# A change to a kernel

A Trainium2 kernel in raw Bass. Each change is traced through the code before it is run; then its result is given, and at the end why.

## The inputs

The reference program's inputs, by name, type and shape:

~~~text
x: float32 [16, 256, 256]
ctx_1024: float32 [16, 256, 256]
L0_xattn_Wq: float32 [256, 256]
L0_xattn_bq: float32 [256]
L0_xattn_Wk: float32 [256, 256]
L0_xattn_bk: float32 [256]
L0_xattn_Wv: float32 [256, 256]
L0_xattn_bv: float32 [256]
L0_xattn_Wo: float32 [256, 256]
L0_xattn_bo: float32 [256]
L0_ffn_w_gate: float32 [704, 256]
L0_ffn_w_up: float32 [704, 256]
L0_ffn_w_down: float32 [256, 704]
L1_ffn_router_weight: float32 [256, 8]
L1_ffn_w1: float32 [8, 256, 704]
L1_ffn_w2: float32 [8, 352, 256]
~~~

## The kernel

This version passes the check below. Parts that the changes do not touch are left out, as marked.

~~~python
from contextlib import ExitStack
import numpy as np
import concourse.bass as bass
from concourse import mybir
F32 = mybir.dt.float32
BF16 = mybir.dt.bfloat16
I32 = mybir.dt.int32
ALU = mybir.AluOpType
ACT = mybir.ActivationFunctionType
X = mybir.AxisListType.X
P = 128
B, S, D = 16, 256, 256
CH = D // P
TT = S // P
# ... lines 15 to 19 left out
TOP_LAGS = 5
HEADS, HD = 16, 16
WINDOW = 128
EXPERTS, EF = 8, 352
# ... lines 24 to 30 left out
JOBS = 71
ROWS = EXPERTS * NT + EXPERTS
# ... lines 33 to 43 stand in the diff
    def psum(name, shape, dt=F32):
        return ctx.enter_context(nc.psum_tensor(name, shape, dt))
# ... lines 46 to 52 stand in the diff
        cols = sb("cols", [P, 3, CH])
        borow = sb("borow", [1, D])
# ... lines 55 to 61 left out
        with nc.Block() as block:
            @block.sync
            def _(sp):
                for j, m in enumerate(("Wq", "Wk", "Wv", "Wo")):
                    sp.dma_start(mats[:, j], w[m].rearrange("(c p) i -> p c i", p=P)).then_inc(loaded, 16)
                for j, m in enumerate(("bq", "bk", "bv")):
# ... lines 68 to 78 stand in the diff
                nc.gpsimd.memset(k.zeros[:], 0.0).then_inc(ids, 1)
                pool.wait_ge(ids, 2)
# ... lines 81 to 91 left out
                nc.gpsimd.tensor_copy(k.identb[:], k.ident[:]).then_inc(ids, 1)
# ... lines 93 to 107 left out
            def _(dve):
# ... lines 109 to 134 left out
            def _(pe):
# ... lines 136 to 157 left out
                        nc.tensor.matmul(ps[:, 3, i * D:(i + 1) * D], mats[:, 2, m, i * P:(i + 1) * P], woT[:, m],
                                         start=(m == 0), stop=(m == CH - 1))
# ... lines 160 to 182 stand in the diff
        w_amax, w_scale, w_inv = (sb("a_w_" + n, [P, GU + DN]) for n in ("amax", "scale", "inv"))
        w_val, w_unit, w_tmp = (sb("a_w_" + n, [P, GU + DN, BLK]) for n in ("val", "unit", "tmp"))
        gu_groups = k.gu[:].rearrange("p j c (g k) -> p (j c g) k", k=BLK)
        dn_groups = k.dn[:].rearrange("p c (g k) -> p (c g) k", k=BLK)
# ... lines 187 to 229 stand in the diff
                    sp.dma_start(k_parts[:, p * P:(p + 1) * P, bass.ds(i * (TT * S), TT * S)].rearrange("s e c -> e s c"),
                                 kp[:, p].rearrange("p s h t -> p s (h t)")).then_inc(st_k[p], 16)
                def store_out(n, i, p):
# ... lines 233 to 264 stand in the diff
                def rest(n, p):
                    pool.wait_ge(k_hi, n + 1)
                    pool.sem_inc(taken, 1)
                    nc.gpsimd.tensor_tensor(ckres[:, p], ck[:, p], kp[:, p, 0], ALU.subtract).then_inc(k_rest, 1)
                def low(n, p):
                    pool.wait_ge(k_mid, n + 1)
                    pool.sem_inc(taken, 1)
                    nc.gpsimd.tensor_tensor(kp[:, p, 2], ckres[:, p], kp[:, p, 1], ALU.subtract).then_inc(k_low, 1)
                def settle_weights(i):
# ... lines 274 to 276 left out
                    pool.drain()
                    for part, at in weight_parts(i):
# ... lines 279 to 285 stand in the diff
                        low(i * 2 + p, p)
                    settle_weights(i)
            @block.scalar
            def _(act):
                def key_high(n, i, p):
                    act.wait_ge(ld_k[p], i * 16 + 16)
# ... lines 292 to 310 stand in the diff
                        m = nc.scalar.activation(xnT[:, p, c], ps_x[:, c], ACT.Copy, accum_out=k.xsum[:, c, bass.ds(n, 1)])
                    m.then_inc(xT_out, 1)
                def step(i, p, n):
                    key_high(n, i, p)
                    if ahead(n, 1):
                        transposed(n + 1, (p + 1) % 2)
# ... lines 317 to 324 stand in the diff
            def _(dve):
                def variance(i, p, n):
                    load(dve, ld_x, i, p)
                    for t in range(TT):
                        nc.vector.bn_stats(stats[:, t], xt[:, p % 2, t])
                    dve.drain()
# ... lines 331 to 343 stand in the diff
                    for part, at in weight_parts(i):
                        nc.vector.tensor_reduce(w_amax[:, at], part, X, ALU.max, apply_absolute_value=True)
# ... lines 346 to 355 left out
                def stretch_weights():
# ... lines 357 to 361 left out
                    nc.vector.tensor_tensor(w_tmp[:], w_val[:], w_unit[:], ALU.add).then_inc(w_stretched, 1)
                def step(i, p, n):
                    dve.wait_ge(g_done, n + 1)
                    dve.wait_ge(y_done, n + 1)
                    for c in range(CH):
                        m = nc.vector.tensor_scalar(g[:, c], ps_g[:, c], k.kbias[:, c:c + 1], None, ALU.add)
                    m.then_inc(g_out, 1)
                    if ahead(n, 2):
                        variance(i, p + 2, n + 2)
                    if p == 0:
# ... lines 372 to 409 stand in the diff
                            m = nc.tensor.transpose(ps_x[:, c, t * P:(t + 1) * P], xn[:, p % 2, t, c * P:(c + 1) * P], k.ident[:])
                    m.then_inc(xT_done, 1)
                def step(i, p, n):
                    pe.wait_ge(xT_out, n + 1)
                    pe.wait_ge(g_out, n + 1)
                    for m_ in range(CH):
                        for c in range(CH):
# ... lines 417 to 452 stand in the diff
        peak = sb("l_peak", [B, 1])
        total = sb("l_total", [B, 1])
# ... lines 455 to 461 stand in the diff
        lag_ready, pe_done, mean_ready, sel_ready, z_ready, e_ready, w_ready, stored, w_turned, w_out = (
            sem("l_" + n) for n in ("lag", "pe", "mean", "sel", "z", "e", "w", "stored", "w_turned", "w_out"))
        CHUNKS = 3 * CH
        with nc.Block() as block:
# ... lines 466 to 472 stand in the diff
                for n in range(2):
                    load_weights(sp, k, mix_rows, n, n)
            @block.gpsimd
            def _(pool):
# ... lines 477 to 479 left out
            def _(pe):
                def turn_weights(first, end):
                    for r in range(first, end):
# ... lines 483 to 485 left out
                        for f in range(FCH):
                            n = min(P, FF - f * P)
                            if which < 2:
                                m = nc.tensor.transpose(flat[:, f * P:f * P + n], k.gu[0:n, which, f, c * P:(c + 1) * P],
                                                        k.ident[0:n, 0:n])
                            else:
# ... lines 492 to 503 stand in the diff
                pe.wait_ge(mean_ready, 1)
                nc.tensor.matmul(ps_a[:, 0:S], k.ones[0:B, 0:1], mean[:], start=True, stop=True).then_inc(pe_done, 1)
                turn_weights(1, 4)
                pe.wait_ge(sel_ready, 1)
                nc.tensor.matmul(ps_b[:, 0:S], k.ones[0:1, 0:B], sel[:], start=True, stop=True).then_inc(pe_done, 1)
                turn_weights(4, CHUNKS)
            @block.scalar
            def _(act):
                def weights_out(first, end):
                    for r in range(first, end):
                        act.wait_ge(w_turned, r + 1)
                        which, c = divmod(r, CH)
                        if which < 2:
                            nc.scalar.activation(k.guT[:, c, which * FF:(which + 1) * FF], ps_w[:, r % 2, 0:FF], ACT.Copy).then_inc(w_out, 1)
                        else:
                            src = ps_w[:, r % 2, 0:FCH * P].rearrange("p (f h) -> p f h", f=FCH)
                            nc.scalar.activation(k.dnT[:, 0:FCH - 1, c * P:(c + 1) * P], src[:, 0:FCH - 1], ACT.Copy)
                            nc.scalar.activation(k.dnT[0:P // 2, FCH - 1, c * P:(c + 1) * P], src[0:P // 2, FCH - 1],
                                                 ACT.Copy).then_inc(w_out, 1)
                weights_out(0, 4)
                act.wait_ge(z_ready, 1)
                nc.scalar.activation(e[:], z[:], ACT.Exp, bias=peak[:], accum_out=total[:]).then_inc(e_ready, 1)
                weights_out(4, CHUNKS)
            @block.vector
            def _(dve):
                dve.wait_ge(pe_done, 1)
                nc.vector.tensor_scalar(mean[:], ps_m[:, 0:S], 1.0 / D, None, ALU.mult).then_inc(mean_ready, 1)
# ... lines 531 to 536 left out
                dve.drain()
# ... lines 538 to 547 stand in the diff
                dve.drain()
                nc.vector.tensor_tensor(z[:], z[:], mask[:], ALU.add)
                dve.drain()
                nc.vector.tensor_reduce(peak[:], z[:], X, ALU.max, negate=True).then_inc(z_ready, 1)
# ... lines 552 to 558 left out
def quant_head(nc, dve, src, groups, amax, scale, inv, val, unit):
    n = src.shape[0]
    nc.vector.tensor_reduce(amax, src, X, ALU.max, apply_absolute_value=True)
# ... lines 562 to 566 left out
    nc.vector.scalar_tensor_tensor(out=val, in0=src, scalar=TIES_DOWN, in1=inv.unsqueeze(2).to_broadcast([n, groups, BLK]),
                                   op0=ALU.mult, op1=ALU.mult)
    dve.drain()
# ... lines 570 to 586 stand in the diff
        moments = sb("b_moments", [P, TT, 2])
        spread = sb("b_spread", [P, TT])
        rstd = sb("b_rstd", [P, 2, TT])
        shift = sb("b_shift", [P, 2, TT])
        xn = sb("b_xn", [P, 2, TT, D])
# ... lines 592 to 608 left out
        ps_m = psum("b_ps_m", [P, 512])
        ps_o = ps_m[:].rearrange("p (t d) -> p t d", t=TT)
        ps_x = ps_m[:].rearrange("p (t c k) -> p t c k", t=TT, c=CH)
        (mix_done, x1_ready, var_ready, rstd_ready, shift_ready, xn_ready, x_stretched, xq_ready, xt_done, qT_ready) = (
            sem("b_" + n) for n in ("mix_done", "x1", "var", "rstd", "shift", "xn", "stretched", "xq", "xt_done", "qT"))
        (gate_done, h_done, silu_done, h_free, stretched, hq_ready, t_done, t_out, d_done, x2_ready) = (
            sem("f_" + n) for n in ("gate", "h_done", "silu", "h_free", "stretched", "hq", "t_done", "t_out",
# ... lines 616 to 620 left out
        xr = lambda n: k.xr[:, bass.ds(n * TT, TT)]
        row = lambda m: k.xr[:, bass.ds(m, 1)].rearrange("p t d -> p (t d)")
        def has(index, limit):
            return not isinstance(index, int) or 0 <= index < limit
        def steps(eng, step):
            for n in range(-3, 1):
                step(n, n // 2, n % 2)
            with eng.Fori(0, (B - 4) // 2) as i:
                step(i * 2 + 1, i, 1)
                step(i * 2 + 2, i + 1, 0)
            for n in range(B - 3, B):
                step(n, n // 2, n % 2)
        with nc.Block() as block:
            @block.sync
# ... lines 635 to 641 stand in the diff
                sp.wait_ge(blanks, 2)
                for q in range(2):
                    rows = table[q * (ROWS // 2) * P:(q + 1) * (ROWS // 2) * P].rearrange("(p a t) o -> p a (t o)", p=ROWS // 4, t=P)
                    sp.dma_start(rows, unused[:].rearrange("p t o -> p (t o)").unsqueeze(1).to_broadcast([ROWS // 4, 2, P * LINE])).then_inc(k.blanked, 16)
                sp.dma_start(x3n[B * S:B * S + P], blank[:]).then_inc(k.blanked, 16)
# ... lines 647 to 652 left out
            def _(pool):
                def rstd_of(n, p):
                    pool.wait_ge(var_ready, n + 1)
# ... lines 656 to 659 left out
                    nc.gpsimd.tensor_tensor(rstd[:, p], spread[:], k.neghalf[:, 0:TT], ALU.pow).then_inc(rstd_ready, 1)
# ... lines 661 to 676 left out
                def step(n, i, p):
                    if has(n + 2, B):
                        settle_x(n + 2)
                    if has(2 * n + 2, NT):
                        settle(2 * n + 2, 0)
                    if has(n + 3, B):
                        rstd_of(n + 3, 1 - p)
                    if has(2 * n + 3, NT):
                        settle(2 * n + 3, 1)
# ... lines 686 to 689 left out
            def _(act):
                def normed(n, p):
                    act.wait_ge(shift_ready, n + 1)
                    after(act, x_stretched, n - 1)
                    for t in range(TT):
                        m = nc.scalar.activation(xn[:, p, t], row(n * TT + t), ACT.Identity, bias=shift[:, p, t:t + 1],
                                                 scale=rstd[:, p, t:t + 1])
                    m.then_inc(xn_ready, 1)
                def turned(n, p):
                    act.wait_ge(xt_done, n + 1)
                    after(act, h_done, 2 * n - 2)
                    nc.scalar.activation(qT[:, p], ps_x, ACT.Copy).then_inc(qT_ready, 1)
                def hidden_turned(m):
# ... lines 703 to 705 left out
                    nc.scalar.activation(hqT[0:P // 2, FCH - 1], bank(FCH - 1)[0:P // 2], ACT.Copy).then_inc(t_out, 1)
# ... lines 707 to 710 left out
                def step(n, i, p):
                    if has(2 * n, NT):
                        hidden_turned(2 * n)
                    if has(2 * n + 3, NT):
                        silu(2 * n + 3, 1)
                    if has(n + 2, B):
                        turned(n + 2, p)
                    if has(2 * n + 1, NT):
                        hidden_turned(2 * n + 1)
                    if has(2 * n + 4, NT):
                        silu(2 * n + 4, 0)
                    if has(n + 3, B):
                        normed(n + 3, 1 - p)
                steps(act, step)
# ... lines 725 to 731 stand in the diff
                    for t in range(TT):
                        nc.vector.bn_stats(stats[:, t:t + 1].rearrange("p t s -> p (t s)"), row(n * TT + t))
# ... lines 734 to 736 left out
                    m.then_inc(var_ready, 1)
                def shift_of(n, p):
                    dve.wait_ge(rstd_ready, n + 1)
                    nc.vector.scalar_tensor_tensor(out=shift[:, p], in0=moments[:, :, 0], scalar=-1.0, in1=rstd[:, p],
                                                   op0=ALU.mult, op1=ALU.mult).then_inc(shift_ready, 1)
                def quant_x(n, p):
                    dve.wait_ge(xn_ready, n + 1)
# ... lines 744 to 746 left out
                    nc.vector.tensor_tensor(x_tmp[:], x_val[:], x_unit[:], ALU.add).then_inc(x_stretched, 1)
                def hidden(m, q):
                    dve.wait_ge(silu_done, m + 1)
                    dve.wait_ge(h_done, m + 1)
                    nc.vector.tensor_tensor(h[:].rearrange("p (a n) -> p a n", a=2), sg[:, q], ps_h[:, 2:4, 0:HALF],
                                            ALU.mult).then_inc(h_free, 1)
# ... lines 753 to 766 left out
                def step(n, i, p):
                    if has(2 * n + 2, NT):
                        quant_h(2 * n + 2, 0)
                    if has(2 * n - 1, NT):
                        finish(2 * n - 1)
                    if has(2 * n + 3, NT):
                        hidden(2 * n + 3, 1)
                    if has(n + 3, B):
                        add(n + 3, i + 1, p + 1)
                    if has(2 * n + 3, NT):
                        quant_h(2 * n + 3, 1)
                    if has(n + 3, B):
                        shift_of(n + 3, 1 - p)
                    if has(2 * n, NT):
                        finish(2 * n)
                    if has(2 * n + 4, NT):
                        hidden(2 * n + 4, 0)
                    if has(n + 3, B):
                        quant_x(n + 3, 1 - p)
                steps(dve, step)
                finish(NT - 1)
                dve.drain()
# ... lines 789 to 800 stand in the diff
                    pe.wait_ge(xq_ready, n + 1)
                    pe.wait_ge(x1_ready, min(n + 2, B) if isinstance(n, int) else n + 2)
# ... lines 803 to 825 left out
                def down(m):
# ... lines 827 to 832 left out
                def step(n, i, p):
                    if has(2 * n, NT):
                        h_turn(2 * n, 0)
                    if has(2 * n + 3, NT):
                        hidden(2 * n + 3, n + 1, 1 - p, 1)
                    if has(n + 3, B):
                        mixed(n + 3, i + 1, p + 1)
                    if has(2 * n, NT):
                        down(2 * n)
                    if has(n + 2, B):
                        x_turn(n + 2)
                    if has(2 * n + 1, NT):
                        h_turn(2 * n + 1, 1)
                    if has(2 * n + 4, NT):
                        hidden(2 * n + 4, n + 2, p, 0)
                    if has(2 * n + 1, NT):
                        down(2 * n + 1)
                steps(pe, step)
def after(eng, sem, value):
    if not isinstance(value, int) or value > 0:
        eng.wait_ge(sem, value)
def stage_window_attention(nc, k, ctx_in, k_parts, q_parts, w1, w2, router, x3n, table, out):
# ... lines 855 to 864 left out
    with ExitStack() as ctx:
        sb, psum, sem = allocators(nc, ctx)
# ... lines 867 to 883 left out
        moments = sb("c_moments", [P, TT, 2])
# ... lines 885 to 900 left out
        ps_o = psum("c_ps_o", [P, 4, S])
        ps_m = psum("c_ps_m", [P, 2, 512])
# ... lines 903 to 923 left out
        seen = k.seen
# ... lines 925 to 930 left out
        def steps(eng, step):
            for n in range(7):
                step(n, n // 2, n % 2)
            with eng.Fori(0, (B - LEAD - 7) // 2) as i:
                step(i * 2 + 7, i + 3, 1)
                step(i * 2 + 8, i + 4, 0)
            for n in range(B - LEAD, B):
                step(n, n // 2, n % 2)
# ... lines 939 to 971 left out
        def sp_store_prob(sp, j, ready, t0, t1):
            sp.wait_ge(p_ready, ready)
            sp.sem_inc(seen, 1)
            rows = x3n[bass.ds(j * (2 * S) + t0 * P, (t1 - t0) * P), D:WIDE]
# ... lines 976 to 1001 left out
        with nc.Block() as block:
            @block.sync
            def _(sp):
# ... lines 1005 to 1488 left out
            def pe_rank(pe, ready, bank, t0, t1):
# ... lines 1490 to 1493 left out
                nc.tensor.matmul(rank, k.ones[:], k.count[:, t0:t1].rearrange("p t e -> p (t e)"), start=False, stop=True,
                                 skip_group_check=True).then_inc(ranked, 1)
            @block.tensor
            def _(pe):
# ... lines 1498 to 1559 left out
                nc.tensor.matmul(ps_s[:, 1, S + E2:S + E2 + EXPERTS], k.ones[:], k.count[:, 2 * TT], start=True, stop=True,
                                 skip_group_check=True).then_inc(summed, 1)
def stage_experts(nc, k, x3n, table, out):
    with ExitStack() as ctx:
        sb, psum, sem = allocators(nc, ctx)
        xb = sb("e_x", [P, 2, WIDE])
        gate = sb("e_gate", [P, 2])
        idx = sb("e_idx", [P, 2], I32)
        row = sb("e_row", [P, 2], I32)
# ... lines 1569 to 1576 left out
        ps_y = psum("e_ps_y", [P, 512])
        ld = [sem("e_ld0"), sem("e_ld1")]
# ... lines 1579 to 1581 left out
        (tx_done, tx_out, h_done, silu_done, g_ready, tg_done, tg_out, y_done, y_out) = (
            sem("e_" + n) for n in ("tx_done", "tx_out", "h_done", "silu", "g", "tg_done", "tg_out", "y_done", "y_out"))
        w1 = k.w1[:].rearrange("p e c f -> p (e c f)")
        w2 = k.w2[:].rearrange("p e c d -> p (e c d)")
        def steps(eng, step):
            with eng.Fori(0, JOBS // 2 - 1) as i:
                step(i * 2 + 1, i, 1)
                step(i * 2 + 2, i + 1, 0)
            for n in range(JOBS - 2, JOBS):
                step(n, n // 2, n % 2)
        with nc.Block() as block:
            @block.sync
            def _(sp):
# ... lines 1595 to 1606 left out
            def _(pool):
# ... lines 1608 to 1631 left out
            def _(act):
# ... lines 1633 to 1635 left out
                def g_out(n):
# ... lines 1637 to 1650 left out
                def step(n, i, p):
                    g_out(n - 1)
                    if not isinstance(n, int) or n < JOBS - 1:
                        silu(n + 1, 1 - p)
                    if not isinstance(n, int) or n < JOBS - 2:
                        x_out(n + 2, p)
# ... lines 1657 to 1659 left out
            def _(dve):
# ... lines 1661 to 1682 left out
                def step(n, i, p):
                    dve.drain()
                    if not isinstance(n, int) or n < JOBS - 1:
                        gate_of(n + 1, 1 - p)
                    if not isinstance(n, int) or n < JOBS - 3:
                        index(n + 3, i + 1 + p, 1 - p)
                    dve.wait_ge(silu_done, n + 1)
                    nc.vector.scalar_tensor_tensor(out=g[:, p], in0=sg[:], scalar=gate[:, p:p + 1], in1=ps_h[:, p, 1, 0:EF],
                                                   op0=ALU.mult, op1=ALU.mult).then_inc(g_ready, 1)
                    if not isinstance(n, int) or n > 1:
                        y_evac(n - 2, i - 1, p)
# ... lines 1694 to 1708 left out
            def _(pe):
# ... lines 1710 to 1732 left out
                def down(n, off):
# ... lines 1734 to 1739 left out
                    m.then_inc(y_done, 1)
# ... lines 1741 to 1746 left out
                def step(n, i, p):
                    more = not isinstance(n, int) or n < JOBS - 1
                    off2 = expert(n - 1) * (ECH * D)
                    if more:
                        off1 = expert(n + 1) * (CH * 2 * EF)
                    g_turn(n - 1, 1 - p)
                    if more:
                        hidden(n + 1, 1 - p, off1)
                    if not isinstance(n, int) or n < JOBS - 2:
                        x_turn(n + 2, p, i + 1)
                    down(n - 1, off2)
                steps(pe, step)
# ... lines 1759 to 1768 stand in the diff
    table = scratch("table", (ROWS * P, LINE), I32)
# ... lines 1770 to 1775 stand in the diff
        k.zeros = sb("zeros", [P, P])
# ... lines 1777 to 1779 left out
        k.onecol = sb("onecol", [P, 2 * B - 1])
        k.eps = sb("eps", [P, 1])
        k.xr = sb("x", [P, NT, D])
        k.mv = sb("moments_x", [P, NT, 2])
        k.neghalf = sb("neghalf", [P, NT])
        k.rstd = sb("rstd_x", [P, NT])
        k.shift = sb("shift_x", [P, NT])
# ... lines 1787 to 1797 left out
        k.seen, k.taken = sem("sp_seen"), sem("pool_taken")
        with nc.Block() as block:
            @block.vector
            def _(dve):
                nc.vector.memset(k.neghalf[:], -0.5).then_inc(setup, 1)
                nc.vector.memset(k.eps[:], EPS).then_inc(setup, 1)
        with ExitStack() as layer0:
            sb0, _, _ = allocators(nc, layer0)
# ... lines 1806 to 1812 left out
            k.gu = sb0("gu", [P, 2, FCH, D])
            k.dn = sb0("dn", [P, CH, FF])
# ... lines 1815 to 1831 stand in the diff
        k.w_loaded = sem("w_experts")
        stage_window_attention(nc, k, ctx_in, k_parts, q_parts, w1, w2, router, x3n, table, out)
# ... lines 1834 to 1837 left out
def kernel(**inputs):
# ... lines 1839 to 1843 left out
    arrays, args = {}, []
    for name in _INS:
        a = _np.ascontiguousarray(inputs[name])
        arrays[f"in_{name}_dram"] = a
        args.append(nc.dram_tensor(f"in_{name}_dram", a.shape, _mybir.dt.from_np(a.dtype), kind="ExternalInput").ap())
# ... lines 1849 to 1854 stand in the diff
    return _np.asarray(r.results[0]["out_0_dram"])[0:B * S].reshape(B, S, D)
~~~

## The check

Each version is built for the chip and then run in the instruction-level simulator with its race detector on. The run must end, and the outputs must be finite and agree with the reference within bounds. A version can fail by a data race, a semaphore race, a deadlock, NaN or inf, wrong values, a read of memory that it has not written, or a refusal by the build. The simulator fills memory that was never written with NaN and refuses most reads of bytes that still belong to an earlier tile.

## Change 1, to the kernel above

~~~diff
--- before.py
+++ after.py
@@ -33,11 +33,18 @@
 WIDE = D + EXPERTS
 LINE = 16
 class Consts:
-    pass
-def layer_norm_scales(nc, dve, var, std_ready, std_value, std, rstd):
-    dve.wait_ge(std_ready, std_value)
-    nc.vector.reciprocal(rstd, std)
-    dve.drain()
+    def sum_rows(self, pe, b, i, p):
+        pe.wait_ge(self.rows_in[p], i * 16 + 16)
+        pick = self.onecol[:, B - 1 - b:2 * B - 1 - b] if isinstance(b, int) else self.onecol[:, bass.ds((B - 1) - b, B)]
+        return self.nc.tensor.matmul(self.ps_lag[:, 0:S], pick, self.rows[:, bass.ds(b, 1)].rearrange("p b s -> p (b s)"),
+                                     start=False, stop=(isinstance(b, int) and b == B - 1), skip_group_check=True)
+    def load_x(self, sp, x, n, p):
+        sp.dma_start(self.xt[:, p], x[bass.ds(n, 1)].rearrange("b (t p) d -> p (b t) d", p=P)).then_inc(self.ld_x[p], 16)
+    def load_ctx(self, sp, ctx_turned, n, p):
+        sp.dma_start(self.cT[:, p], ctx_turned[bass.ds(n, 1)].rearrange("b (c p) s -> p (b c) s", p=P)).then_inc(self.ld_c[p], 16)
+    def load_heads(self, sp, ctx_heads, i, p):
+        sp.dma_start(self.ck[:, p].rearrange("p h t -> p (h t)"),
+                     ctx_heads[p * P:(p + 1) * P, bass.ds(i * (TT * S), TT * S)]).then_inc(self.ld_k[p], 16)
 def allocators(nc, ctx):
     def sb(name, shape, dt=F32):
         return ctx.enter_context(nc.sbuf_tensor(name, shape, dt))
@@ -46,7 +53,7 @@
     def sem(name):
         return ctx.enter_context(nc.semaphore(name))
     return sb, psum, sem
-def stage_weights(nc, k, w):
+def stage_weights(nc, k, w, x, ctx_turned, ctx_heads):
     with ExitStack() as ctx:
         sb, psum, sem = allocators(nc, ctx)
         mats = sb("mats", [P, 4, CH, D])
@@ -68,11 +75,17 @@
                     for c in range(CH):
                         sp.dma_start(cols[:, j, c:c + 1], w[m].rearrange("(c p a) -> c p a", p=P, a=1)[c]).then_inc(loaded, 16)
                 sp.dma_start(borow[:], w["bo"].rearrange("(a d) -> a d", a=1)).then_inc(loaded, 16)
+                k.load_x(sp, x, 0, 0)
+                k.load_ctx(sp, ctx_turned, 0, 0)
+                k.load_heads(sp, ctx_heads, 0, 0)
+                k.load_x(sp, x, 1, 1)
                 full = (FCH - 1) * P
                 for j, m in enumerate(("gate", "up")):
                     sp.dma_start(k.gu[:, j, 0:FCH - 1], w[m][0:full].rearrange("(c p) i -> p c i", p=P)).then_inc(k.ffn_loaded, 16)
                     sp.dma_start(k.gu[0:FF - full, j, FCH - 1], w[m][full:FF]).then_inc(k.ffn_loaded, 16)
                 sp.dma_start(k.dn[:], w["down"].rearrange("(c p) f -> p c f", p=P)).then_inc(k.ffn_loaded, 16)
+                k.load_ctx(sp, ctx_turned, 1, 1)
+                k.load_heads(sp, ctx_heads, 0, 1)
             @block.gpsimd
             def _(pool):
                 nc.gpsimd.memset(k.ones[:], 1.0).then_inc(ids, 1)
@@ -160,23 +173,18 @@
                 for m in range(CH):
                     nc.tensor.matmul(ps[:, 4, 0:D], bvw[:, m], woT[:, m], start=(m == 0), stop=False)
                 nc.tensor.matmul(ps[:, 4, 0:D], k.ones[0:1, :], borow[:], start=False, stop=True).then_inc(pe_done, 1)
-def stage_correlate(nc, k, x, ctx_in, ctx_heads, lag_rows, ctx_vo, k_parts):
+def stage_correlate(nc, k, x, ctx_turned, ctx_heads, lag_rows, k_parts):
     with ExitStack() as ctx:
         sb, psum, sem = allocators(nc, ctx)
-        xt = sb("a_x", [P, 2, TT, D])
-        ct = sb("a_ctx", [P, 2, TT, D])
+        xt, cT, ck, ld_x, ld_c, ld_k = k.xt, k.cT, k.ck, k.ld_x, k.ld_c, k.ld_k
         stats = sb("a_stats", [P, TT, 6])
         moments = sb("a_moments", [P, TT, 2])
         std = sb("a_std", [P, TT])
-        rstd = sb("a_rstd", [P, TT])
+        rstd, shift = (sb("a_" + n, [P, 2, TT]) for n in ("rstd", "shift"))
         xn = sb("a_xn", [P, 2, TT, D])
         xnT = sb("a_xnT", [P, 2, CH, S])
-        cT = sb("a_ctxT", [P, 2, CH, S + P])
-        cTr = sb("a_ctxTr", [P, 2, CH, TT, P])
         g = sb("a_g", [P, CH, S])
         y = sb("a_y", [P, 2, S + P])
-        vo = sb("a_vo", [P, 2, TT, D])
-        ck = sb("a_ck", [P, 2, TT, S])
         ckres = sb("a_ckres", [P, 2, TT, S])
         kp = sb("a_kp", [P, 2, 3, TT, S], BF16)
         GU, DN = 2 * FCH * D // BLK // (B // 2), CH * FF // BLK // (B // 2)
@@ -187,43 +195,43 @@
         def weight_parts(i):
             return ((gu_groups[:, bass.ds(i * GU, GU)], slice(0, GU)), (dn_groups[:, bass.ds(i * DN, DN)], slice(GU, GU + DN)))
         ps_x = psum("a_ps_x", [P, CH, S])
-        ps_c = psum("a_ps_c", [P, CH, S])
         ps_g = psum("a_ps_g", [P, CH, S])
         ps_y = psum("a_ps_y", [P, 512])
         ps_v = psum("a_ps_v", [P, TT, D])
-        ld_x = [sem("a_ldx0"), sem("a_ldx1")]
-        ld_c = [sem("a_ldc0"), sem("a_ldc1")]
-        (var_ready, std_ready, xn_ready, xT_done, xT_out, cT_done, cT_out, g_done, g_out,
+        (var_ready, std_ready, shift_ready, xn_ready, xT_done, xT_out, g_done, g_out,
          y_done, y_out, v_done, v_out) = (sem("a_" + n) for n in (
-             "var", "std", "xn", "xT_done", "xT_out", "cT_done", "cT_out", "g_done", "g_out",
+             "var", "std", "shift", "xn", "xT_done", "xT_out", "g_done", "g_out",
              "y_done", "y_out", "v_done", "v_out"))
         w_scaled, w_stretched = sem("a_w_scaled"), sem("a_w_stretched")
         taken = k.taken
         st_y = [sem("a_sty0"), sem("a_sty1")]
-        st_v = [sem("a_stv0"), sem("a_stv1")]
-        ld_k = [sem("a_ldk0"), sem("a_ldk1")]
         st_k = [sem("a_stk0"), sem("a_stk1")]
         k_hi, k_rest, k_mid, k_low = (sem("a_" + n) for n in ("k_hi", "k_rest", "k_mid", "k_low"))
         def steps(eng, step):
-            with eng.Fori(0, B // 2 - 1) as i:
+            for n in range(4):
+                step(n // 2, n % 2, n)
+            with eng.Fori(0, B // 2 - 3) as i:
                 for p in range(2):
-                    step(i, p, i * 2 + p)
+                    step(i + 2, p, i * 2 + 4 + p)
             for p in range(2):
                 step(B // 2 - 1, p, B - 2 + p)
         ahead = lambda n, d: not isinstance(n, int) or n + d < B
+        since = lambda n, d: not isinstance(n, int) or n >= d
+        project = lambda n: k.xr[:, bass.ds(n * TT, TT)]
         load = lambda eng, sems, i, p: eng.wait_ge(sems[p % 2], (i + p // 2) * 16 + 16)
         with nc.Block() as block:
             @block.sync
             def _(sp):
-                def load_in(n, i, p):
-                    sp.wait_ge(xn_ready, n + 1)
-                    sp.dma_start(xt[:, p], x[bass.ds(n, 1)].rearrange("b (t p) d -> p (b t) d", p=P)).then_inc(ld_x[p], 16)
-                    sp.wait_ge(cT_done, n + 1)
-                    sp.dma_start(ct[:, p], ctx_in[bass.ds(n, 1)].rearrange("b (t p) d -> p (b t) d", p=P)).then_inc(ld_c[p], 16)
-                    sp.wait_ge(k_rest, n + 1)
+                def load_rows(n, p):
+                    after(sp, xn_ready, n - 1)
+                    k.load_x(sp, x, n, p)
+                def load_keys(n, i, p):
+                    after(sp, k_rest, n - 1)
                     sp.sem_inc(k.seen, 1)
-                    sp.dma_start(ck[:, p].rearrange("p h t -> p (h t)"),
-                                 ctx_heads[p * P:(p + 1) * P, bass.ds(i * (TT * S), TT * S)]).then_inc(ld_k[p], 16)
+                    k.load_heads(sp, ctx_heads, i, p)
+                def load_context(n, p):
+                    sp.wait_ge(y_done, n)
+                    k.load_ctx(sp, ctx_turned, n, p)
                 def store_keys(n, i, p):
                     sp.wait_ge(k_low, n + 1)
                     sp.sem_inc(k.seen, 1)
@@ -233,32 +241,36 @@
                     sp.wait_ge(y_out, n + 2)
                     sp.sem_inc(k.seen, 1)
                     sp.dma_start(lag_rows[bass.ds(n, 1)].rearrange("b p j -> p (b j)"), y[:, p]).then_inc(st_y[p], 16)
-                    sp.wait_ge(v_out, n + 2)
-                    sp.sem_inc(k.seen, 1)
-                    sp.dma_start(ctx_vo[bass.ds(n, 1)].rearrange("b (t p) d -> p (b t) d", p=P), vo[:, p]).then_inc(st_v[p], 16)
                 def skewed(n, i, p):
                     sp.wait_ge(st_y[p], i * 16 + 16)
                     sp.sem_inc(k.seen, 1)
+                    after(sp, k.rows_in[p], i * 16)
+                    sp.sem_inc(k.seen, 1)
                     sp.dma_start(k.rows[:, bass.ds(n, 1)].rearrange("p b s -> p (b s)"),
-                                 bass.AP(tensor=lag_rows.tensor, offset=n * (P * (S + P)), ap=[[S + P + 1, P], [1, S]])).then_inc(k.rows_in, 16)
-                for n in range(4):
-                    load_in(n, n // 2, n % 2)
-                    if n == 3:
-                        store_keys(0, 0, 0)
-                        store_out(0, 0, 0)
-                with sp.Fori(0, B // 2 - 2) as i:
+                                 bass.AP(tensor=lag_rows.tensor, offset=n * (P * (S + P)), ap=[[S + P + 1, P], [1, S]])).then_inc(k.rows_in[p], 16)
+                def step(i, p, n):
+                    if ahead(n, 1):
+                        load_rows(n + 1, 1 - p)
+                    load_keys(n, i, p)
+                    if since(n, 3):
+                        store_keys(n - 3, i - 2 + p, 1 - p)
+                        store_out(n - 3, i - 2 + p, 1 - p)
+                    if since(n, 4):
+                        skewed(n - 4, i - 2, p)
+                    load_context(n, p)
+                for n in range(2, 6):
+                    step(n // 2, n % 2, n)
+                with sp.Fori(0, B // 2 - 4) as i:
                     for p in range(2):
-                        load_in(i * 2 + 4 + p, i + 2, p)
-                        store_keys(i * 2 + 1 + p, i + p, 1 - p)
-                        store_out(i * 2 + 1 + p, i + p, 1 - p)
-                        skewed(i * 2 + p, i, p)
+                        step(i + 3, p, i * 2 + 6 + p)
+                for p in range(2):
+                    step(B // 2 - 1, p, B - 2 + p)
+                skewed(B - 4, B // 2 - 2, 0)
                 for n in range(B - 3, B):
                     store_keys(n, n // 2, n % 2)
                     store_out(n, n // 2, n % 2)
-                    skewed(n - 1, (n - 1) // 2, (n - 1) % 2)
-                skewed(B - 1, B // 2 - 1, 1)
+                    skewed(n, n // 2, n % 2)
                 for p in range(2):
-                    sp.wait_ge(st_v[p], 16 * (B // 2))
                     sp.wait_ge(st_k[p], 16 * (B // 2))
             @block.gpsimd
             def _(pool):
@@ -279,7 +291,6 @@
                         m = nc.gpsimd.tensor_tensor(part, w_val[:, at], w_scale[:, at].unsqueeze(2).to_broadcast([P, at.stop - at.start, BLK]),
                                                     ALU.mult)
                     m.then_inc(k.w_settled, 1)
-                pool.sem_inc(k_rest, 2)
                 with pool.Fori(0, B // 2) as i:
                     for p in range(2):
                         rest(i * 2 + p, p)
@@ -292,19 +303,18 @@
                     after(act, st_k[p], i * 16)
                     nc.scalar.activation(kp[:, p, 0], ck[:, p], ACT.Copy).then_inc(k_hi, 1)
                 def key_middle(n, p):
-                    act.wait_ge(k_rest, n + 3)
+                    act.wait_ge(k_rest, n + 1)
                     nc.scalar.activation(kp[:, p, 1], ckres[:, p], ACT.Copy).then_inc(k_mid, 1)
                 def std_of(n):
                     act.wait_ge(var_ready, n + 1)
                     nc.scalar.activation(std[:], moments[:, :, 1], ACT.Sqrt, bias=k.eps[:, 0:1]).then_inc(std_ready, 1)
+                def normed(n, p):
+                    act.wait_ge(shift_ready, n + 1)
+                    after(act, xT_done, n - 1)
+                    for t in range(TT):
+                        m = nc.scalar.activation(xn[:, p, t], xt[:, p, t], ACT.Identity, bias=shift[:, p, t:t + 1], scale=rstd[:, p, t:t + 1])
+                    m.then_inc(xn_ready, 1)
                 def transposed(n, p):
-                    act.wait_ge(cT_done, n + 3)
-                    after(act, y_done, n)
-                    nc.scalar.activation(cT[:, p, :, 0:S], ps_c[:], ACT.Copy)
-                    nc.scalar.activation(cT[:, p, :, S:S + P], ps_c[:, :, 0:P], ACT.Copy)
-                    nc.scalar.activation(cTr[:, p].rearrange("p c t k -> p (c t) k"),
-                                         ps_c[:].rearrange("p c (t k) -> p (c t) k", t=TT)[:, :, ::-1],
-                                         ACT.Copy).then_inc(cT_out, 1)
                     act.wait_ge(xT_done, n + 1)
                     after(act, g_out, n)
                     for c in range(CH):
@@ -317,8 +327,11 @@
                     if ahead(n, 2):
                         std_of(n + 2)
                     key_middle(n, p)
-                std_of(0)
-                std_of(1)
+                    if ahead(n, 2):
+                        normed(n + 2, p)
+                for n in range(2):
+                    std_of(n)
+                    normed(n, n)
                 transposed(0, 0)
                 steps(act, step)
             @block.vector
@@ -331,13 +344,14 @@
                     for t in range(TT):
                         m = nc.vector.bn_aggr(moments[:, t], stats[:, t])
                     m.then_inc(var_ready, 1)
-                def normed(n, p):
-                    layer_norm_scales(nc, dve, moments, std_ready, n + 1, std[:], rstd[:])
-                    after(dve, xT_done, n - 1)
-                    for t in range(TT):
-                        m = nc.vector.tensor_scalar(xn[:, p, t], xt[:, p, t], moments[:, t, 0:1], rstd[:, t:t + 1],
-                                                    ALU.subtract, ALU.mult)
-                    m.then_inc(xn_ready, 1)
+                def shift_of(n, p):
+                    dve.wait_ge(std_ready, n + 1)
+                    after(dve, xn_ready, n - 1)
+                    dve.sem_inc(w_scaled, 1)
+                    nc.vector.reciprocal(rstd[:, p], std[:])
+                    dve.drain()
+                    nc.vector.scalar_tensor_tensor(out=shift[:, p], in0=moments[:, :, 0], scalar=-1.0, in1=rstd[:, p],
+                                                   op0=ALU.mult, op1=ALU.mult).then_inc(shift_ready, 1)
                 def scale_weights(i):
                     after(dve, k.w_settled, i)
                     dve.sem_inc(w_scaled, 1)
@@ -372,38 +386,29 @@
                         scale_weights(i)
                     else:
                         stretch_weights()
+                    if ahead(n, 2):
+                        shift_of(n + 2, p)
                     after(dve, st_y[p], i * 16)
                     dve.sem_inc(w_scaled, 1)
                     dve.wait_ge(y_done, n + 2)
                     nc.vector.tensor_copy(y[:, p, 0:S], ps_y[:, 0:S])
                     nc.vector.tensor_copy(y[:, p, S:S + P], ps_y[:, 0:P]).then_inc(y_out, 1)
-                    if ahead(n, 2):
-                        normed(n + 2, p)
-                    after(dve, st_v[p], i * 16)
-                    dve.sem_inc(w_scaled, 1)
                     dve.wait_ge(v_done, n + 1)
-                    nc.vector.tensor_tensor(vo[:, p], ps_v[:], k.obias[:].unsqueeze(1).to_broadcast([P, TT, D]),
+                    nc.vector.tensor_tensor(project(n), ps_v[:], k.obias[:].unsqueeze(1).to_broadcast([P, TT, D]),
                                             ALU.add).then_inc(v_out, 1)
-                dve.sem_inc(xn_ready, 2)
                 dve.sem_inc(g_out, 1)
                 dve.sem_inc(y_out, 1)
                 dve.sem_inc(v_out, 1)
                 for n in range(2):
                     variance(0, n, n)
-                    normed(n, n)
+                    shift_of(n, n)
                 dve.wait_ge(k.ffn_loaded, 16 * 5)
                 steps(dve, step)
                 dve.drain()
             @block.tensor
             def _(pe):
                 def transposes(i, p, n):
-                    load(pe, ld_c, i, p)
-                    after(pe, cT_out, n)
-                    for c in range(CH):
-                        for t in range(TT):
-                            m = nc.tensor.transpose(ps_c[:, c, t * P:(t + 1) * P], ct[:, p % 2, t, c * P:(c + 1) * P], k.ident[:])
-                    m.then_inc(cT_done, 1)
-                    pe.wait_ge(xn_ready, n + 3)
+                    pe.wait_ge(xn_ready, n + 1)
                     after(pe, xT_out, n)
                     for c in range(CH):
                         for t in range(TT):
@@ -417,36 +422,38 @@
                             m = nc.tensor.matmul(ps_g[:, m_], k.qk[:, c, m_ * P:(m_ + 1) * P], xnT[:, p, c],
                                                  start=(c == 0), stop=(c == CH - 1))
                     m.then_inc(g_done, 1)
+                    if since(n, 4):
+                        k.sum_rows(pe, n - 4, i - 2, p)
                     if ahead(n, 1):
                         transposes(i, p + 1, n + 1)
-                    pe.wait_ge(cT_out, n + 1)
+                    pe.wait_ge(ld_c[p], i * 16 + 16)
                     pe.wait_ge(v_out, n + 1)
                     for t in range(TT):
                         for c in range(CH):
-                            m = nc.tensor.matmul(ps_v[:, t], cTr[:, p, c, t], k.ov[:, c], start=(c == 0), stop=(c == CH - 1))
+                            m = nc.tensor.matmul(ps_v[:, t], cT[:, p, c, t * P:(t + 1) * P][:, ::-1], k.ov[:, c], start=(c == 0), stop=(c == CH - 1))
                     m.then_inc(v_done, 1)
                     pe.wait_ge(g_out, n + 2)
                     pe.wait_ge(y_out, n + 1)
                     for a in range(TT):
                         for c in range(CH):
-                            m = nc.tensor.matmul(ps_y[:, 0:S], g[:, c, a * P:(a + 1) * P], cT[:, p, c, a * P:a * P + S],
+                            turned = cT[:, p, c].rearrange("p (a s) -> p a s", a=TT)
+                            m = nc.tensor.matmul(ps_y[:, 0:S], g[:, c, a * P:(a + 1) * P], turned if a == 0 else turned[:, ::-1],
                                                  start=(a == 0 and c == 0), stop=(a == TT - 1 and c == CH - 1))
                     m.then_inc(y_done, 1)
-                pe.sem_inc(cT_done, 2)
                 pe.sem_inc(y_done, 1)
+                for c in range(CH):
+                    nc.tensor.matmul(k.ps_lag[:, 0:S], k.ones[:, 0:B], k.bqbk_wide[:, c], start=(c == 0), stop=False, skip_group_check=True)
                 transposes(0, 0, 0)
                 steps(pe, step)
-def stage_lags(nc, k, x, ctx_vo, mix_rows):
+def stage_lags(nc, k, x, mix_rows):
     with ExitStack() as ctx:
         sb, psum, sem = allocators(nc, ctx)
-        rows = k.rows
         mean = sb("l_mean", [B, S])
         allmean = sb("l_all", [1, S])
         top = sb("l_top", [1, 8])
         where = sb("l_where", [1, 8], mybir.dt.uint32)
         wheref = sb("l_wheref", [1, 8])
         lag = sb("l_lag", [1, S])
-        hit = sb("l_hit", [1, TOP_LAGS, S])
         sel = sb("l_sel", [1, S])
         mask = sb("l_mask", [B, S])
         z = sb("l_z", [B, S])
@@ -455,7 +462,7 @@
         inv = sb("l_inv", [B, 1])
         e = sb("l_e", [B, S])
         twice = sb("l_twice", [B, 2, S])
-        ps_m = psum("l_ps_m", [B, 512])
+        ps_m = k.ps_lag
         ps_a = psum("l_ps_a", [1, 512])
         ps_b = psum("l_ps_b", [B, 512])
         ps_w = psum("l_ps_w", [P, 2, 1024])
@@ -466,7 +473,7 @@
             @block.sync
             def _(sp):
                 for n in range(2):
-                    load_mixed(sp, k, x, ctx_vo, n, n)
+                    load_mixed(sp, k, x, n, n)
                 sp.wait_ge(w_ready, 1)
                 sp.dma_start(mix_rows.rearrange("b (r u) -> b r u", r=2), twice[:]).then_inc(stored, 16)
                 sp.wait_ge(stored, 16)
@@ -492,12 +499,9 @@
                                 m = nc.tensor.transpose(flat[0:n, f * P:(f + 1) * P], k.dn[:, c, f * P:f * P + n], k.ident[:])
                         m.then_inc(w_turned, 1)
                 for c in range(CH):
-                    nc.tensor.matmul(ps_m[:, 0:S], k.xsum[:, c], k.qlag_wide[:, c], start=(c == 0), stop=False)
-                for c in range(CH):
-                    nc.tensor.matmul(ps_m[:, 0:S], k.ones[:, 0:B], k.bqbk_wide[:, c], start=False, stop=False)
-                pe.wait_ge(k.rows_in, 16 * B)
-                for b in range(B):
-                    m = nc.tensor.matmul(ps_m[:, 0:S], k.onecol[:, B - 1 - b:2 * B - 1 - b], rows[:, b], start=False, stop=(b == B - 1))
+                    nc.tensor.matmul(ps_m[:, 0:S], k.xsum[:, c], k.qlag_wide[:, c], start=False, stop=False, skip_group_check=True)
+                for b in range(B - 4, B):
+                    m = k.sum_rows(pe, b, b // 2, b % 2)
                 m.then_inc(pe_done, 1)
                 pe.wait_ge(k.w_settled, B // 2)
                 turn_weights(0, 1)
@@ -538,10 +542,12 @@
                 nc.vector.tensor_copy(wheref[:], where[:])
                 dve.wait_ge(lag_ready, 1)
                 dve.drain()
-                for j in range(TOP_LAGS):
-                    nc.vector.tensor_scalar(hit[:, j], lag[:], wheref[:, j:j + 1], None, ALU.is_equal)
-                dve.drain()
-                nc.vector.tensor_reduce(sel[:], hit[:].rearrange("p j s -> p s j"), X, ALU.add).then_inc(sel_ready, 1)
+                nc.vector.tensor_scalar(sel[:], lag[:], wheref[:, 0:1], None, ALU.is_equal)
+                for j in range(1, TOP_LAGS):
+                    dve.drain()
+                    m = nc.vector.scalar_tensor_tensor(out=sel[:], in0=lag[:], scalar=wheref[:, j:j + 1], in1=sel[:],
+                                                       op0=ALU.is_equal, op1=ALU.add)
+                m.then_inc(sel_ready, 1)
                 dve.wait_ge(pe_done, 3)
                 nc.vector.tensor_scalar(mask[:], ps_b[:, 0:S], -1.0, BIG, ALU.add, ALU.mult)
                 nc.vector.tensor_tensor(z[:], mean[:], ps_b[:, 0:S], ALU.mult)
@@ -570,17 +576,16 @@
     nc.vector.tensor_scalar(unit.bitcast(I32), val.bitcast(I32), EXPONENT, None, ALU.bitwise_and)
     dve.drain()
     return nc.vector.tensor_scalar(unit, unit, 1.0, ROUND_HALF, ALU.max, ALU.mult)
-def load_mixed(sp, k, x, ctx_vo, n, p):
+def load_mixed(sp, k, x, n, p):
     sp.dma_start(k.x_in[:, p], x[bass.ds(n, 1)].rearrange("b (t p) d -> p (b t) d", p=P)).then_inc(k.mix_in[p], 16)
-    sp.dma_start(k.vo_in[:, p], ctx_vo[bass.ds(n, 1)].rearrange("b (t p) d -> p (b t) d", p=P)).then_inc(k.mix_in[p], 16)
 def load_weights(sp, k, mix_rows, n, p):
     sp.dma_start(k.mix[:, p], bass.AP(tensor=mix_rows.tensor, offset=n * (2 * S) + 1,
                                       ap=[[1, P], [P, TT], [1, S]])).then_inc(k.mix_in[p], 16)
-def stage_mix_ffn(nc, k, x, ctx_vo, mix_rows, x3n, table, out):
+def stage_mix_ffn(nc, k, x, mix_rows, x3n, table, out):
     with ExitStack() as ctx:
         sb, psum, sem = allocators(nc, ctx)
         GX, GH = TT * D // BLK, FF // BLK
-        xt, vo, mix, ld = k.x_in, k.vo_in, k.mix, k.mix_in
+        xt, mix, ld = k.x_in, k.mix, k.mix_in
         unused = sb("unused", [ROWS // 4, P, LINE], I32)
         blank = sb("blank", [P, WIDE])
         stats = sb("b_stats", [P, TT, 6])
@@ -635,7 +640,7 @@
             def _(sp):
                 def load(n, p):
                     after(sp, x1_ready, n - 1)
-                    load_mixed(sp, k, x, ctx_vo, n, p)
+                    load_mixed(sp, k, x, n, p)
                     load_weights(sp, k, mix_rows, n, p)
                 for n in range(2, 4):
                     load(n, n % 2)
@@ -725,7 +730,7 @@
             @block.vector
             def _(dve):
                 def add(n, i, p):
-                    dve.wait_ge(ld[p % 2], (i + p // 2) * 48 + 48)
+                    dve.wait_ge(ld[p % 2], (i + p // 2) * 32 + 32)
                     dve.wait_ge(mix_done, n + 1)
                     nc.vector.tensor_tensor(xr(n), ps_o, xt[:, p % 2], ALU.add).then_inc(x1_ready, 1)
                     dve.drain()
@@ -789,12 +794,12 @@
             @block.tensor
             def _(pe):
                 def mixed(n, i, p):
-                    pe.wait_ge(ld[p % 2], (i + p // 2) * 48 + 48)
+                    pe.wait_ge(ld[p % 2], (i + p // 2) * 32 + 32)
                     after(pe, qT_ready, n - 1)
                     after(pe, x1_ready, n)
                     for t in range(TT):
                         for r in range(TT):
-                            m = nc.tensor.matmul(ps_o[:, t], mix[:, p % 2, r, t * P:(t + 1) * P], vo[:, p % 2, TT - 1 - r],
+                            m = nc.tensor.matmul(ps_o[:, t], mix[:, p % 2, r, t * P:(t + 1) * P], row(n * TT + TT - 1 - r),
                                                  start=(r == 0), stop=(r == TT - 1))
                     m.then_inc(mix_done, 1)
                 def x_turn(n):
@@ -1759,10 +1764,9 @@
                 off2 = expert(JOBS - 1) * (ECH * D)
                 g_turn(JOBS - 1, (JOBS - 1) % 2)
                 down(JOBS - 1, off2)
-def xattn_ffn(nc, x, ctx_in, ctx_heads, Wq, bq, Wk, bk, Wv, bv, Wo, bo, w_gate, w_up, w_down, router, w1, w2, out):
+def xattn_ffn(nc, x, ctx_in, ctx_heads, ctx_turned, Wq, bq, Wk, bk, Wv, bv, Wo, bo, w_gate, w_up, w_down, router, w1, w2, out):
     scratch = lambda name, shape, dt=F32: nc.dram_tensor(name, shape, dt, kind="Internal").ap()
     lag_rows = scratch("lag_rows", (B, P, S + P))
-    ctx_vo = scratch("ctx_vo", (B, S, D))
     mix_rows = scratch("mix_rows", (B, 2 * S))
     k_parts = scratch("k_parts", (3, B * HD, HEADS * S), BF16)
     x3n = scratch("x3n", (B * S + P, WIDE))
@@ -1770,6 +1774,7 @@
     with ExitStack() as ctx:
         sb, psum, sem = allocators(nc, ctx)
         k = Consts()
+        k.nc = nc
         k.ident = sb("ident", [P, P])
         k.identb = sb("identb", [P, P], BF16)
         k.ones = sb("ones", [P, P])
@@ -1815,17 +1820,25 @@
             k.ffn_loaded = sem("ffn_loaded")
             k.rows = sb0("rows", [P, B, S])
             k.x_in = sb0("b_x", [P, 2, TT, D])
-            k.vo_in = sb0("b_vo", [P, 2, TT, D])
+            k.xt = sb0("a_x", [P, 2, TT, D])
+            k.cT = sb0("a_ctxT", [P, 2, CH, S])
+            k.ck = sb0("a_ck", [P, 2, TT, S])
+            k.ld_x, k.ld_c, k.ld_k = ([sem(f"a_ld{what}{p}") for p in range(2)] for what in "xck")
             k.mix = sb0("b_mix", [P, 2, TT, S])
-            k.rows_in, k.w_settled = sem("rows_in"), sem("w_settled")
+            k.rows_in = [sem("rows_in0"), sem("rows_in1")]
+            k.w_settled = sem("w_settled")
             k.mix_in = [sem("b_ld0"), sem("b_ld1")]
             k.guT = sb0("guT", [P, CH, 2 * FF])
             k.dnT = sb0("dnT", [P, FCH, D])
             stage_weights(nc, k, {"Wq": Wq, "Wk": Wk, "Wv": Wv, "Wo": Wo, "bq": bq, "bk": bk, "bv": bv, "bo": bo,
-                                  "gate": w_gate, "up": w_up, "down": w_down})
-            stage_correlate(nc, k, x, ctx_in, ctx_heads, lag_rows, ctx_vo, k_parts)
-            stage_lags(nc, k, x, ctx_vo, mix_rows)
-            stage_mix_ffn(nc, k, x, ctx_vo, mix_rows, x3n, table, out)
+                                  "gate": w_gate, "up": w_up, "down": w_down},
+                          x, ctx_turned, ctx_heads)
+            with ExitStack() as lags:
+                _, psum0, _ = allocators(nc, lags)
+                k.ps_lag = psum0("ps_lag", [B, 512])
+                stage_correlate(nc, k, x, ctx_turned, ctx_heads, lag_rows, k_parts)
+                stage_lags(nc, k, x, mix_rows)
+            stage_mix_ffn(nc, k, x, mix_rows, x3n, table, out)
         q_parts = scratch("q_parts", (B, CH, 3, P, S), BF16)
         k.w1 = sb("w1", [P, EXPERTS, CH, 2 * EF])
         k.w2 = sb("w2", [P, EXPERTS, ECH, D])
@@ -1849,6 +1862,9 @@
     by_head = _np.ascontiguousarray(_np.asarray(inputs['ctx_1024']).reshape(B, S, HEADS, HD).transpose(0, 3, 2, 1)).reshape(B * HD, HEADS * S)
     arrays["in_ctx_heads_dram"] = by_head
     args.insert(2, nc.dram_tensor("in_ctx_heads_dram", by_head.shape, _mybir.dt.from_np(by_head.dtype), kind="ExternalInput").ap())
+    turned = _np.ascontiguousarray(_np.asarray(inputs['ctx_1024']).transpose(0, 2, 1))
+    arrays["in_ctx_turned_dram"] = turned
+    args.insert(3, nc.dram_tensor("in_ctx_turned_dram", turned.shape, _mybir.dt.from_np(turned.dtype), kind="ExternalInput").ap())
     out = nc.dram_tensor("out_0_dram", (B * S + P, D), _mybir.dt.float32, kind="ExternalOutput").ap()
     xattn_ffn(nc, *args, out)
     r = _run(nc, [arrays], core_ids=[0])
~~~

### Trace

1. The diff, hunk by hunk.
- `Consts` gains `sum_rows` (`rows_in[p]`, `ps_lag`), `load_x`, `load_ctx` and `load_heads`. `layer_norm_scales` goes.
- `stage_weights` now issues x0, ctx0, heads for 0, x1, ctx1 and heads for 1 into `k.xt`, `k.cT`, `k.ck`.
- `stage_correlate` buffers: `ct`, `cTr` and `vo` go. `cT` shrinks to S columns. `rstd` and `shift` are double-buffered. `ps_c` and the `cT_done`/`cT_out`/`st_v` semaphores go.
- `steps` peels n = 0..3, then loops, then does the last two.
- SP in correlate has new `load_rows`, `load_keys`, `load_context` and a `step` run from n = 2. `rows_in` is split in two.
- Pool drops `sem_inc(k_rest, 2)`. ScalarE takes over `normed`. VectorE gets `shift_of`. The projection goes to `k.xr`.
- PE reads `cT` reversed, sums lag rows early and drops the context transposes.
- `stage_lags` uses `k.ps_lag`, and `sel` is accumulated in place.
- `stage_mix_ffn` makes two loads per slot (32 instead of 48), and `mixed` reads `row(...)`.
- Top level: new allocations, semaphores and an `in_ctx_turned_dram` input at index 3.

2. Arguments and names. `args.insert(2, ...)` then `args.insert(3, ...)` gives x, ctx_in, ctx_heads, ctx_turned, matching the new signature. `k.nc` is set before `sum_rows` uses it. `k.ps_lag` exists before `stage_correlate`. This closes.

3. PSUM. Correlate holds `ps_lag` 1, `ps_x` 1, `ps_g` 1, `ps_y` 1 and `ps_v` 1, five banks. Lags holds `ps_lag` 1, `ps_a` 1, `ps_b` 1 and `ps_w` 4, seven of eight banks. It fits.

4. Reversed operands. `cT[:, p, c, t*P:(t+1)*P][:, ::-1]` is a stationary operand of 128 columns with step -1. The Trainium skill's fast weight load range includes negative column steps down to -1,023, and dim 0 is untouched. The moving operand `turned[:, ::-1]` swaps two halves of 128 inside one row. Neither leaves the tensor.

5. Key path. Does the removed `sem_inc(k_rest, 2)` leave a stale offset? `key_middle` now waits `n + 1`, which `rest(n)` meets. `load_keys(2)` waits `k_rest >= 1`, so `rest(0)` has read `ck[:, 0]`. ScalarE's `key_high(0)` is ahead of that through `k_hi`. Offsets agree.

6. `normed` on ScalarE reads `xt` with no wait on `ld_x`. `variance` waits `ld_x`, `shift_ready` follows it, and `normed` waits `shift_ready >= n + 1`, so the load is covered. For `xn[:, p]`, `after(act, xT_done, n - 1)` means the transposes of n - 2 are complete. For `shift[:, p]`, `after(dve, xn_ready, n - 1)` covers the reader two back. `std` is rewritten by `std_of(1)` only after `var_ready` 2, which VectorE raises after the drained `reciprocal` of `shift_of(0)`. These close.

7. x loads, run by hand. `stage_weights` issues `k.load_x(sp, x, 0, 0)` and `k.load_x(sp, x, 1, 1)`, leaving `ld_x[0] = 16` and `ld_x[1] = 16`. The next SP block begins at `for n in range(2, 6): step(n // 2, n % 2, n)`, and `step` opens with `if ahead(n, 1): load_rows(n + 1, 1 - p)`. Trip n = 2 loads x3 into slot 1. Trip n = 3 loads x4 into slot 0. The Fori trips load x7 onwards, and the tail n = 14 loads x15. Which line loads x2? The prologue stops at x1 and `step(2)` starts at x3. The SP function is printed whole across the diff and its context lines, and no `load_rows(2, 0)` or `k.load_x(sp, x, 2, 0)` stands in it. Batches loaded are 0, 1, 3, ..., 15, fifteen of sixteen.

8. What waits for x2. VectorE's `step(0, 0, 0)` calls `variance(0, 2, 2)`, whose `load(dve, ld_x, 0, 2)` is `wait_ge(ld_x[0], (0 + 1) * 16 + 16)`, that is 32. The value is 16. Only another slot-0 load raises it.

9. Could x4 satisfy it by arriving early, making this wrong values instead? SP at n = 3 calls `load_rows(4, 0)`, which first does `after(sp, xn_ready, 3)`. `xn_ready` no longer has an initial bonus, since `dve.sem_inc(xn_ready, 2)` is removed. Its increments are `normed(0)` and `normed(1)`, giving 2. The third comes from `normed(2)`, which waits `shift_ready >= 3`. That comes from `shift_of(2)`, later in the same VectorE step than the blocked `variance(2)`. The cycle is VectorE waiting on `ld_x[0] >= 32`, SP waiting on `xn_ready >= 3`, and ScalarE waiting on `var_ready >= 3` in `std_of(2)`. No other line increments any of the three.

10. Are both points reached? VectorE step 0 first needs `g_done >= 1` from PE step 0, where `xT_out` 1 comes from `transposed(0, 0)` and `g_out` has its `sem_inc`. It also needs `y_done >= 1`, given by PE's `sem_inc`. VectorE raises `g_out` to 2 and then stops. SP at n = 2 needs `xn_ready >= 2` for x3 (met), `k_rest >= 1` from Pool (met), and `y_done >= 2` for `load_context(2, 0)`. PE step 0 gives the last after `g_out >= 2`, `y_out >= 1` and `v_out >= 1`, all available. In between, `transposes(0, 1, 1)` needs `xn_ready >= 2` and `xT_out >= 1`, also met. So SP arrives at n = 3 and stops.

11. Context and lag rows. ctx0 and ctx1 are preloaded and `load_context(2)` starts at 2, so that sequence has no gap; nor do the keys. Only rows run one ahead. `skewed(n - 4)` and `sum_rows(n - 4)` first pair at n = 4, after the stall. The last four rows are summed in lags, sixteen in total.

12. Mix stage. Two transfers of 16 per slot give 32, matching both new waits. `row(n * TT + TT - 1 - r)` reads projections of batch n, and `add` writes `xr(n)` only after `mix_done`. No earlier fault appears there.

13. Weighing. The accesses before the stall are ordered by the waits of steps 5, 6 and 10, and no build objection is visible, though SBUF totals rest on left-out lines. The missing load of x2 depends on no schedule: VectorE, SP and ScalarE wait in a ring during the first correlate step. The forecast is a deadlock.

Verdict before the run: it deadlocks (chance of passing: 3 in 100).

### Result

The version was refused by the build.

~~~text
AssertionError: matmul: the stationary operand (lhsT) lowers to [[1024, 128], [-1, 128]], whose free dimension has a negative step; the compiler back end reads the stationary operand back to front, so lhsT cannot be reversed (the compiler back end: "RHS AP cannot have negative stride")
  line 408, in stage_correlate: @block.tensor
  line 447, in _: steps(pe, step)
  line 212, in steps: step(n // 2, n % 2, n)
  line 433, in step: m = nc.tensor.matmul(ps_v[:, t], cT[:, p, c, t * P:(t + 1) * P][:, ::-1], k.ov[:, c], start=(c == 0), stop=(c == CH - 1))
~~~

## Why change 1 failed

Another version passed the same check. Against the failing version (the hunks that bear on the fault; one other is left out):

~~~diff
--- before.py
+++ after.py
@@ -258,6 +257,7 @@
                     if since(n, 4):
                         skewed(n - 4, i - 2, p)
                     load_context(n, p)
+                load_rows(2, 0)
                 for n in range(2, 6):
                     step(n // 2, n % 2, n)
                 with sp.Fori(0, B // 2 - 4) as i:
@@ -430,21 +430,22 @@
                     pe.wait_ge(v_out, n + 1)
                     for t in range(TT):
                         for c in range(CH):
-                            m = nc.tensor.matmul(ps_v[:, t], cT[:, p, c, t * P:(t + 1) * P][:, ::-1], k.ov[:, c], start=(c == 0), stop=(c == CH - 1))
+                            m = nc.tensor.matmul(ps_v[:, t], cT[:, p, c, t * P:(t + 1) * P], k.ov[:, c], start=(c == 0), stop=(c == CH - 1))
                     m.then_inc(v_done, 1)
                     pe.wait_ge(g_out, n + 2)
                     pe.wait_ge(y_out, n + 1)
                     for a in range(TT):
                         for c in range(CH):
                             turned = cT[:, p, c].rearrange("p (a s) -> p a s", a=TT)
-                            m = nc.tensor.matmul(ps_y[:, 0:S], g[:, c, a * P:(a + 1) * P], turned if a == 0 else turned[:, ::-1],
+                            m = nc.tensor.matmul(ps_y[:, 0:S], g[:, c, a * P:(a + 1) * P], turned[:, :, ::-1] if a == 0 else turned[:, ::-1, ::-1],
                                                  start=(a == 0 and c == 0), stop=(a == TT - 1 and c == CH - 1))
                     m.then_inc(y_done, 1)
                 pe.sem_inc(y_done, 1)
                 for c in range(CH):
                     nc.tensor.matmul(k.ps_lag[:, 0:S], k.ones[:, 0:B], k.bqbk_wide[:, c], start=(c == 0), stop=False, skip_group_check=True)
                 transposes(0, 0, 0)
-                steps(pe, step)
+                for n in range(B):
+                    step(n // 2, n % 2, n)
 def stage_lags(nc, k, x, mix_rows):
     with ExitStack() as ctx:
         sb, psum, sem = allocators(nc, ctx)
@@ -1862,7 +1863,7 @@
     by_head = _np.ascontiguousarray(_np.asarray(inputs['ctx_1024']).reshape(B, S, HEADS, HD).transpose(0, 3, 2, 1)).reshape(B * HD, HEADS * S)
     arrays["in_ctx_heads_dram"] = by_head
     args.insert(2, nc.dram_tensor("in_ctx_heads_dram", by_head.shape, _mybir.dt.from_np(by_head.dtype), kind="ExternalInput").ap())
-    turned = _np.ascontiguousarray(_np.asarray(inputs['ctx_1024']).transpose(0, 2, 1))
+    turned = _np.ascontiguousarray(_np.asarray(inputs['ctx_1024']).reshape(B, TT, P, D)[:, :, ::-1].transpose(0, 3, 1, 2)).reshape(B, D, S)
     arrays["in_ctx_turned_dram"] = turned
     args.insert(3, nc.dram_tensor("in_ctx_turned_dram", turned.shape, _mybir.dt.from_np(turned.dtype), kind="ExternalInput").ap())
     out = nc.dram_tensor("out_0_dram", (B * S + P, D), _mybir.dt.float32, kind="ExternalOutput").ap()
~~~

The fault is the stationary operand `cT[:, p, c, t * P:(t + 1) * P][:, ::-1]` of the `ps_v` matmul. One partition row of `cT` holds 2 · CH · S = 2 · 2 · 256 = 1024 elements. The view therefore lowers to `[[1024, 128], [-1, 128]]`: 128 partitions, then 128 columns walked backwards. The deciding rule comes from the message: lhsT may not have a negative free step, because the compiler back end reads the stationary operand back to front. The traceback runs through the peeled `step(n // 2, n % 2, n)`, so likely the first trip met it. The moving operand `turned[:, ::-1]` is not named.

The kernel before the change had no such view. ScalarE wrote a reversed copy into `cTr` with `[:, :, ::-1]` on its own read of `ps_c`, and PE read `cTr[:, p, c, t]` forwards.

The repair cures it. The host now reverses the 128 positions inside each block with `[:, :, ::-1]`, and PE reads `cT[:, p, c, t * P:(t + 1) * P]` forwards. The moving operand undoes the reversal with `turned[:, :, ::-1]` and `turned[:, ::-1, ::-1]`. Both products keep their values.

On a chip. The build refuses this version, so no program exists and nothing reaches a chip.

The trace in hindsight. Step 4 went wrong. It quoted the right operand, then passed it on the Trainium skill's range for fast weight load, a column step from -1,023 to 1,024. That range says when the fast load applies. It was taken as permission for a reversed lhsT, and it does not conflict with the message. Step 13's "no build objection is visible" rests on the same slip. The printed code showed the `[:, ::-1]` on the second matmul argument, and that this change replaced a materialised `cTr` with it, which called for checking the operand's own rule.

The second fault, in steps 7 to 10, stands up on a recount. `stage_weights` loads x0 and x1, `step(2)` starts at x3, and `variance(0, 2, 2)` waits for 32 on `ld_x[0]` while it holds 16. The hang is not run, since the build stopped first. The passing version does not have it: it adds `load_rows(2, 0)` before the SP loop.

To carry over. When a change replaces a reversed copy with a reversed view, check which matmul operand carries the negative step: this build refuses it on the stationary side. A range given for fast weight load is a speed condition and does not establish that the operand is legal.
